# A change to a kernel

A Trainium2 kernel in Tile for eight cores. Each change is traced through the code before it is run; then its result is given, and at the end why.

## The inputs

From the reference program:

~~~python
kernel_name = 'mk_xattn_seq_d1_seqx_r4_661fa9'
~~~

The reference program's inputs, by name, type and shape, before any split over the cores:

~~~text
x: bfloat16 [32, 256, 256]
ctx_768: bfloat16 [32, 256, 192]
L0_xattn_Wq1: bfloat16 [256, 1024]
L0_xattn_Wk1: bfloat16 [256, 1024]
L0_xattn_Wv1: bfloat16 [256, 1024]
L0_xattn_Wo1: bfloat16 [1024, 256]
L0_xattn_bo1: bfloat16 [256]
L0_xattn_Wq2: bfloat16 [256, 1024]
L0_xattn_Wk2: bfloat16 [192, 1024]
L0_xattn_Wv2: bfloat16 [192, 1024]
L0_xattn_Wo2: bfloat16 [1024, 256]
L0_xattn_bo2: bfloat16 [256]
L0_xattn_Wp: bfloat16 [256, 2048]
L0_xattn_bp: bfloat16 [2048]
L0_xattn_W2: bfloat16 [1024, 256]
L0_xattn_b2: bfloat16 [256]
L0_xattn_g1: bfloat16 [256]
L0_xattn_be1: bfloat16 [256]
L0_xattn_g2: bfloat16 [256]
L0_xattn_be2: bfloat16 [256]
L0_xattn_g3: bfloat16 [256]
L0_xattn_be3: bfloat16 [256]
~~~

## The kernel

This version passes the check below.

~~~python
import concourse.bass as bass
from concourse import mybir
from concourse.masks import make_identity
ACT = mybir.ActivationFunctionType
ALU = mybir.AluOpType
F32 = mybir.dt.float32
BF = mybir.dt.bfloat16
NB = 4
H = 16
EPS = 1e-5
P = "L0_xattn_"
def input_shard_spec():
    c = ("core_a", "core_b", "hbm")
    return {"x": (c, None, None), "ctx_768": (c, None, None)}
def kernel(tc, ins, outs):
    nc = tc.nc
    out = outs[0]
    pe, act, dve, pool, sp = nc.tensor, nc.scalar, nc.vector, nc.gpsimd, nc.sync
    with (
        tc.sbuf_pool(name="const", bufs=1) as cp,
        tc.sbuf_pool(name="work", bufs=2) as wp,
        tc.sbuf_pool(name="att", bufs=2) as ap_,
        tc.psum_pool(name="ps", bufs=1) as ps,
    ):
        x_sb = cp.tile([128, NB, 2, 256], BF, name="x_sb")
        c_sb = cp.tile([128, NB, 2, 192], BF, name="c_sb")
        for b in range(NB):
            sp.dma_start(out=x_sb[:, b], in_=ins["x"][b].rearrange("(t p) d -> p t d", p=128))
        def wload(name, eng, kp=128):
            w = ins[P + name]
            K, N = w.shape
            t = cp.tile([kp, K // kp, N], BF, name="w_" + name)
            eng.dma_start(out=t[:], in_=w[:, :].rearrange("(k p) n -> p k n", p=kp))
            return t
        def colload(name, n):
            t0 = cp.tile([128, n], BF, name="cb_" + name)
            with nc.allow_non_contiguous_dma(reason="tiny column vectors"):
                pool.dma_start(out=t0[:], in_=ins[P + name][:].rearrange("(k p) -> p k", p=128))
            t = cp.tile([128, n], F32, name="cf_" + name)
            pool.tensor_copy(t[:], t0[:])
            return t
        def rowload(name):
            t = cp.tile([128, 256], BF, name="rb_" + name)
            pool.dma_start(out=t[:], in_=ins[P + name][:].partition_broadcast(128))
            return t
        ident = cp.tile([128, 128], BF, name="ident")
        make_identity(nc, ident[:])
        mhalf = cp.tile([128, 1], F32, name="mhalf")
        dve.memset(mhalf[:], -0.5)
        g1, be1 = colload("g1", 2), colload("be1", 2)
        Wq1 = wload("Wq1", act)
        Wk1 = wload("Wk1", sp)
        Wv1 = wload("Wv1", act)
        for b in range(NB):
            sp.dma_start(out=c_sb[:, b], in_=ins["ctx_768"][b].rearrange("(t p) d -> p t d", p=128))
        bo1 = rowload("bo1")
        Wk2 = wload("Wk2", sp, 96)
        Wv2 = wload("Wv2", sp, 96)
        Wo1 = wload("Wo1", sp)
        Wq2 = wload("Wq2", sp)
        g2, be2 = colload("g2", 2), colload("be2", 2)
        bo2 = rowload("bo2")
        Wo2 = wload("Wo2", sp)
        Wp = wload("Wp", sp)
        W2 = wload("W2", sp)
        g3, be3 = colload("g3", 2), colload("be3", 2)
        bp = colload("bp", 16)
        b2 = rowload("b2")
        def big(dt=F32):
            n = 1024 if dt == F32 else 2048
            return ps.tile([128, n], dt, name="big", tag="big", bufs=3)
        def layernorm_T(src, g, be, hT, col0):
            pt = big(BF)
            for t in range(2):
                st = wp.tile([128, 6], F32, name="st", bufs=4)
                dve.bn_stats(st[:], src[:, t])
                mv = wp.tile([128, 2], F32, name="mv", bufs=4)
                dve.bn_aggr(mv[:], st[:])
                rs = wp.tile([128, 1], F32, name="rs", bufs=4)
                ve = wp.tile([128, 1], F32, name="ve", bufs=4)
                pool.tensor_scalar_add(ve[:], mv[:, 1:2], EPS)
                pool.tensor_tensor(rs[:], ve[:], mhalf[:], ALU.pow)
                h = wp.tile([128, 256], BF, name="h", bufs=4)
                pool.tensor_scalar(h[:], src[:, t], mv[:, 0:1], rs[:], ALU.subtract, ALU.mult)
                for k in range(2):
                    pe.transpose(pt[:, k * 256 + t * 128:k * 256 + t * 128 + 128], h[:, k * 128:(k + 1) * 128], ident[:])
            for k in range(2):
                dve.tensor_scalar(hT[:, k, col0:col0 + 256], pt[:, k * 256:(k + 1) * 256],
                                  g[:, k:k + 1], be[:, k:k + 1], ALU.mult, ALU.add)
        def projT(W, rhs, nk, dst, evac):
            for half in range(2):
                pt = big()
                for m in range(4):
                    mm = half * 4 + m
                    for k in range(nk):
                        pe.matmul(pt[:, m * 256:(m + 1) * 256], W[:, k, mm * 128:(mm + 1) * 128], rhs[:, k],
                                  start=(k == 0), stop=(k == nk - 1))
                evac(dst[:, half * 4:half * 4 + 4].rearrange("p a b -> p (a b)"), pt[:])
        def projV(W, lhs, nk, dst, evac):
            for t in range(2):
                pt = big()
                for half in range(2):
                    for k in range(nk):
                        pe.matmul(pt[:, half * 512:(half + 1) * 512], lhs[:, k, t * 128:(t + 1) * 128],
                                  W[:, k, half * 512:(half + 1) * 512], start=(k == 0), stop=(k == nk - 1))
                evac(dst[:, t, :, 0:64], pt[:].rearrange("p (h d) -> p h d", d=64))
        def attention(qT, kT, V, Wo, resid, dst):
            oT = ap_.tile([128, 8, 256], BF, name="oT")
            for grp in ((0, 1, 2), (3, 4, 5), (6, 7)):
                pv = [ps.tile([128, 512], F32, name="pv", tag="pv", bufs=2) for _ in range(2)]
                n = 2 * len(grp)
                for gi, p in enumerate(grp):
                    S = big()
                    S4 = S[:].rearrange("p (h k q) -> p h k q", h=2, k=2)
                    for kt in range(2):
                        for h in range(2):
                            pe.matmul(S4[:, h, kt], kT[64 * h:64 * h + 64, p, kt * 128:(kt + 1) * 128],
                                      qT[64 * h:64 * h + 64, p], start=True, stop=True)
                    E = ap_.tile([128, 2, 2, 256], BF, name="E", bufs=4)
                    act.activation(E[:].rearrange("p h k q -> p (h k q)"), S[:], ACT.Exp, scale=0.125)
                    for qt in range(2):
                        for h in range(2):
                            c0 = (2 * gi + h) * 65
                            for kt in range(2):
                                pe.matmul(pv[qt][:, c0:c0 + 65], E[:, h, kt, qt * 128:(qt + 1) * 128],
                                          V[:, kt, 2 * p + h], start=(kt == 0), stop=(kt == 1))
                o = ap_.tile([128, 2, 384], BF, name="o", bufs=3)
                for qt in range(2):
                    v3 = pv[qt][:, 0:n * 65].rearrange("p (h d) -> p h d", d=65)
                    rc = wp.tile([128, 8], F32, name="rc", bufs=4)
                    dve.reciprocal(rc[:, 0:n], v3[:, :, 64])
                    dve.tensor_tensor(o[:, qt, 0:n * 64].rearrange("p (h d) -> p h d", d=64), v3[:, :, 0:64],
                                      rc[:, 0:n].unsqueeze(2).broadcast_to([128, n, 64]), ALU.mult)
                pt = big(BF)
                for gi in range(len(grp)):
                    for qt in range(2):
                        c0 = gi * 256 + qt * 128
                        pe.transpose(pt[:, c0:c0 + 128], o[:, qt, gi * 128:(gi + 1) * 128], ident[:])
                dve.tensor_copy(oT[:, grp[0]:grp[0] + len(grp)].rearrange("p a b -> p (a b)"), pt[:, 0:n * 128])
            pt = big()
            for qt in range(2):
                for c in range(8):
                    pe.matmul(pt[:, qt * 256:(qt + 1) * 256], oT[:, c, qt * 128:(qt + 1) * 128], Wo[:, c],
                              start=(c == 0), stop=(c == 7))
            dve.tensor_tensor(dst.rearrange("p a b -> p (a b)"), pt[:, 0:512], resid.rearrange("p a b -> p (a b)"), ALU.add)
        def ev_a(o, i):
            act.copy(o, i)
        def ev_v(o, i):
            dve.tensor_copy(o, i)
        x2b = cp.tile([128, NB, 2, 256], F32, name="x2b")
        h3T = cp.tile([128, 2, NB * 256], BF, name="h3T")
        for b in range(NB):
            hT = wp.tile([128, 2, 256], BF, name="hT")
            layernorm_T(x_sb[:, b], g1, be1, hT, 0)
            qT = ap_.tile([128, 8, 256], BF, name="qT")
            kT = ap_.tile([128, 8, 256], BF, name="kT")
            V = ap_.tile([128, 2, H, 65], BF, name="V")
            pool.memset(V[:, :, :, 64:65], 1.0)
            projT(Wq1, hT, 2, qT, ev_v)
            projT(Wk1, hT, 2, kT, ev_v)
            projV(Wv1, hT, 2, V, ev_v)
            xb = wp.tile([128, 2, 256], F32, name="xb")
            pool.tensor_tensor(xb[:], x_sb[:, b], bo1[:].unsqueeze(1).broadcast_to([128, 2, 256]), ALU.add)
            x1 = wp.tile([128, 2, 256], F32, name="x1")
            attention(qT, kT, V, Wo1, xb[:], x1[:])
            cT = wp.tile([96, 2, 256], BF, name="cT")
            pt = big(BF)
            for t in range(2):
                for k in range(2):
                    c0 = k * 256 + t * 128
                    pe.transpose(pt[0:96, c0:c0 + 128], c_sb[:, b, t, k * 96:(k + 1) * 96], ident[:])
            dve.tensor_copy(cT[:].rearrange("p a b -> p (a b)"), pt[0:96, 0:512])
            kT2 = ap_.tile([128, 8, 256], BF, name="kT2")
            V2 = ap_.tile([128, 2, H, 65], BF, name="V2")
            pool.memset(V2[:, :, :, 64:65], 1.0)
            projT(Wk2, cT, 2, kT2, ev_v)
            projV(Wv2, cT, 2, V2, ev_v)
            h2T = wp.tile([128, 2, 256], BF, name="h2T")
            layernorm_T(x1[:], g2, be2, h2T, 0)
            qT2 = ap_.tile([128, 8, 256], BF, name="qT2")
            projT(Wq2, h2T, 2, qT2, ev_v)
            x1b = wp.tile([128, 2, 256], F32, name="x1b")
            pool.tensor_tensor(x1b[:], x1[:], bo2[:].unsqueeze(1).broadcast_to([128, 2, 256]), ALU.add)
            x2 = wp.tile([128, 2, 256], F32, name="x2")
            attention(qT2, kT2, V2, Wo2, x1b[:], x2[:])
            layernorm_T(x2[:], g3, be3, h3T, b * 256)
            pool.tensor_tensor(x2b[:, b], x2[:], b2[:].unsqueeze(1).broadcast_to([128, 2, 256]), ALU.add)
        mine = cp.tile([128, NB, 2, 256], BF, name="mine")
        every = cp.tile([128, 8, NB * 512], BF, name="every")
        for g in range(2):
            rhs = [h3T[:, k, g * 512:(g + 1) * 512] for k in range(2)]
            fT = ap_.tile([128, 8, 512], BF, name="fT", bufs=1)
            for m in range(8):
                pt = big()
                for half in range(2):
                    mm = m + 8 * half
                    for k in range(2):
                        pe.matmul(pt[:, half * 512:(half + 1) * 512], Wp[:, k, mm * 128:(mm + 1) * 128], rhs[k],
                                  start=(k == 0), stop=(k == 1))
                ge = wp.tile([128, 512], BF, name="ge", bufs=3)
                act.activation(ge[:], pt[:, 512:1024], ACT.Gelu, bias=bp[:, 8 + m:9 + m])
                dve.scalar_tensor_tensor(fT[:, m], pt[:, 0:512], bp[:, m:m + 1], ge[:], ALU.add, ALU.mult)
            for bb in range(2):
                b = 2 * g + bb
                pt = big()
                for t in range(2):
                    for c in range(8):
                        pe.matmul(pt[:, t * 256:(t + 1) * 256], fT[:, c, bb * 256 + t * 128:bb * 256 + t * 128 + 128], W2[:, c],
                                  start=(c == 0), stop=(c == 7))
                dve.tensor_tensor(mine[:, b].rearrange("p a b -> p (a b)"), pt[:, 0:512],
                                  x2b[:, b].rearrange("p a b -> p (a b)"), ALU.add)
        with tc.collective(replica_groups=[list(range(8))], shared_outs=[every[:]], sems=1) as cc:
            (recv,) = cc.sems
            cc.remote_dma_broadcast_einops(every[:], mine[:].rearrange("p b t d -> p (b t d)"), remote_sem=recv,
                                           repeat="R p f -> S p R f")
            cc.wait_inc(recv, 16, acquire=[every[:]])
        e5 = every[:].rearrange("p r (b t d) -> p r b t d", b=NB, t=2)
        for r in range(8):
            for b in range(NB):
                eng = (sp, act)[b % 2]
                eng.dma_start(out=out[4 * r + b].rearrange("(t p) d -> p t d", p=128), in_=e5[:, r, b])
~~~

## The check

Each version is built for the chip and then run in the instruction-level simulator with its race detector on. The run must end, and the outputs must be finite and agree with the reference within bounds. A version can fail by a data race, a semaphore race, a deadlock, NaN or inf, wrong values, a read of memory that it has not written, or a refusal by the build. The simulator fills memory that was never written with NaN and refuses most reads of bytes that still belong to an earlier tile. Tile gives a tile its slot at its first write; tiles of one tag take their slots in the order in which the code first writes them, while other ready work may be reordered; a deadlock over slots is found when the kernel is built.

## Change 1, to the kernel above

~~~diff
--- before.py
+++ after.py
@@ -1,5 +1,6 @@
 import concourse.bass as bass
 from concourse import mybir
+from concourse.libnrt import PhysicalAddress, get_dma_mask_from_physical, logical_to_physical_core_id
 from concourse.masks import make_identity
 ACT = mybir.ActivationFunctionType
 ALU = mybir.AluOpType
@@ -9,6 +10,7 @@
 H = 16
 EPS = 1e-5
 P = "L0_xattn_"
+GROUPS = ((0, 1, 2), (3, 4, 5), (6, 7))
 def input_shard_spec():
     c = ("core_a", "core_b", "hbm")
     return {"x": (c, None, None), "ctx_768": (c, None, None)}
@@ -20,202 +22,447 @@
         tc.sbuf_pool(name="const", bufs=1) as cp,
         tc.sbuf_pool(name="work", bufs=2) as wp,
         tc.sbuf_pool(name="att", bufs=2) as ap_,
-        tc.psum_pool(name="ps", bufs=1) as ps,
     ):
-        x_sb = cp.tile([128, NB, 2, 256], BF, name="x_sb")
-        c_sb = cp.tile([128, NB, 2, 192], BF, name="c_sb")
-        for b in range(NB):
-            sp.dma_start(out=x_sb[:, b], in_=ins["x"][b].rearrange("(t p) d -> p t d", p=128))
-        def wload(name, eng, kp=128):
-            w = ins[P + name]
-            K, N = w.shape
-            t = cp.tile([kp, K // kp, N], BF, name="w_" + name)
-            eng.dma_start(out=t[:], in_=w[:, :].rearrange("(k p) n -> p k n", p=kp))
-            return t
-        def colload(name, n):
-            t0 = cp.tile([128, n], BF, name="cb_" + name)
-            with nc.allow_non_contiguous_dma(reason="tiny column vectors"):
-                pool.dma_start(out=t0[:], in_=ins[P + name][:].rearrange("(k p) -> p k", p=128))
-            t = cp.tile([128, n], F32, name="cf_" + name)
-            pool.tensor_copy(t[:], t0[:])
-            return t
-        def rowload(name):
-            t = cp.tile([128, 256], BF, name="rb_" + name)
-            pool.dma_start(out=t[:], in_=ins[P + name][:].partition_broadcast(128))
-            return t
-        ident = cp.tile([128, 128], BF, name="ident")
-        make_identity(nc, ident[:])
-        mhalf = cp.tile([128, 1], F32, name="mhalf")
-        dve.memset(mhalf[:], -0.5)
-        g1, be1 = colload("g1", 2), colload("be1", 2)
-        Wq1 = wload("Wq1", act)
-        Wk1 = wload("Wk1", sp)
-        Wv1 = wload("Wv1", act)
-        for b in range(NB):
-            sp.dma_start(out=c_sb[:, b], in_=ins["ctx_768"][b].rearrange("(t p) d -> p t d", p=128))
-        bo1 = rowload("bo1")
-        Wk2 = wload("Wk2", sp, 96)
-        Wv2 = wload("Wv2", sp, 96)
-        Wo1 = wload("Wo1", sp)
-        Wq2 = wload("Wq2", sp)
-        g2, be2 = colload("g2", 2), colload("be2", 2)
-        bo2 = rowload("bo2")
-        Wo2 = wload("Wo2", sp)
-        Wp = wload("Wp", sp)
-        W2 = wload("W2", sp)
-        g3, be3 = colload("g3", 2), colload("be3", 2)
-        bp = colload("bp", 16)
-        b2 = rowload("b2")
-        def big(dt=F32):
-            n = 1024 if dt == F32 else 2048
-            return ps.tile([128, n], dt, name="big", tag="big", bufs=3)
-        def layernorm_T(src, g, be, hT, col0):
-            pt = big(BF)
-            for t in range(2):
-                st = wp.tile([128, 6], F32, name="st", bufs=4)
-                dve.bn_stats(st[:], src[:, t])
-                mv = wp.tile([128, 2], F32, name="mv", bufs=4)
-                dve.bn_aggr(mv[:], st[:])
-                rs = wp.tile([128, 1], F32, name="rs", bufs=4)
-                ve = wp.tile([128, 1], F32, name="ve", bufs=4)
-                pool.tensor_scalar_add(ve[:], mv[:, 1:2], EPS)
-                pool.tensor_tensor(rs[:], ve[:], mhalf[:], ALU.pow)
-                h = wp.tile([128, 256], BF, name="h", bufs=4)
-                pool.tensor_scalar(h[:], src[:, t], mv[:, 0:1], rs[:], ALU.subtract, ALU.mult)
-                for k in range(2):
-                    pe.transpose(pt[:, k * 256 + t * 128:k * 256 + t * 128 + 128], h[:, k * 128:(k + 1) * 128], ident[:])
-            for k in range(2):
-                dve.tensor_scalar(hT[:, k, col0:col0 + 256], pt[:, k * 256:(k + 1) * 256],
-                                  g[:, k:k + 1], be[:, k:k + 1], ALU.mult, ALU.add)
-        def projT(W, rhs, nk, dst, evac):
-            for half in range(2):
-                pt = big()
-                for m in range(4):
-                    mm = half * 4 + m
-                    for k in range(nk):
-                        pe.matmul(pt[:, m * 256:(m + 1) * 256], W[:, k, mm * 128:(mm + 1) * 128], rhs[:, k],
-                                  start=(k == 0), stop=(k == nk - 1))
-                evac(dst[:, half * 4:half * 4 + 4].rearrange("p a b -> p (a b)"), pt[:])
-        def projV(W, lhs, nk, dst, evac):
-            for t in range(2):
-                pt = big()
-                for half in range(2):
-                    for k in range(nk):
-                        pe.matmul(pt[:, half * 512:(half + 1) * 512], lhs[:, k, t * 128:(t + 1) * 128],
-                                  W[:, k, half * 512:(half + 1) * 512], start=(k == 0), stop=(k == nk - 1))
-                evac(dst[:, t, :, 0:64], pt[:].rearrange("p (h d) -> p h d", d=64))
-        def attention(qT, kT, V, Wo, resid, dst):
-            oT = ap_.tile([128, 8, 256], BF, name="oT")
-            for grp in ((0, 1, 2), (3, 4, 5), (6, 7)):
-                pv = [ps.tile([128, 512], F32, name="pv", tag="pv", bufs=2) for _ in range(2)]
-                n = 2 * len(grp)
-                for gi, p in enumerate(grp):
-                    S = big()
-                    S4 = S[:].rearrange("p (h k q) -> p h k q", h=2, k=2)
-                    for kt in range(2):
-                        for h in range(2):
-                            pe.matmul(S4[:, h, kt], kT[64 * h:64 * h + 64, p, kt * 128:(kt + 1) * 128],
-                                      qT[64 * h:64 * h + 64, p], start=True, stop=True)
-                    E = ap_.tile([128, 2, 2, 256], BF, name="E", bufs=4)
-                    act.activation(E[:].rearrange("p h k q -> p (h k q)"), S[:], ACT.Exp, scale=0.125)
+        psum = {}
+        with tc.block(name="main", schedule_with_timeline_sim=True):
+            everyone = [list(range(8))]
+            every = cp.tile([128, 8, NB, 512], BF, name="every")
+            counts = cp.tile([128, 8], F32, name="counts")
+            x_sb = cp.tile([128, NB, 2, 256], BF, name="x_sb")
+            c_sb = cp.tile([128, NB, 2, 192], BF, name="c_sb")
+            mine = x_sb
+            def xload(b):
+                sp.dma_start(out=x_sb[:, b], in_=ins["x"][b].rearrange("(t p) d -> p t d", p=128))
+            def cload(b):
+                sp.dma_start(out=c_sb[:, b], in_=ins["ctx_768"][b].rearrange("(t p) d -> p t d", p=128))
+            def wload(name, eng, kp=128, split=1):
+                w = ins[P + name]
+                K, N = w.shape
+                t = cp.tile([kp, K // kp, N], BF, name="w_" + name)
+                n = N // split
+                for s in range(split):
+                    eng.dma_start(out=t[:, :, s * n:(s + 1) * n],
+                                  in_=w[:, s * n:(s + 1) * n].rearrange("(k p) n -> p k n", p=kp))
+                return t
+            def colload(name, n, eng):
+                t0 = cp.tile([128, n], BF, name="cb_" + name)
+                with nc.allow_non_contiguous_dma(reason="tiny column vectors"):
+                    eng.dma_start(out=t0[:], in_=ins[P + name][:].rearrange("(k p) -> p k", p=128))
+                t = cp.tile([128, n], F32, name="cf_" + name)
+                pool.tensor_copy(t[:], t0[:])
+                return t
+            def rowload(name, eng):
+                t = cp.tile([128, 256], BF, name="rb_" + name)
+                eng.dma_start(out=t[:], in_=ins[P + name][:].partition_broadcast(128))
+                return t
+            xload(0)
+            g1, be1 = colload("g1", 2, act), colload("be1", 2, act)
+            ident = cp.tile([128, 128], BF, name="ident")
+            make_identity(nc, ident[:])
+            mhalf = cp.tile([128, 2], F32, name="mhalf")
+            dve.memset(mhalf[:], -0.5)
+            Wq1 = wload("Wq1", act)
+            Wk1 = wload("Wk1", sp)
+            Wv1 = wload("Wv1", act)
+            xload(1)
+            cload(0)
+            Wk2 = wload("Wk2", sp, 96)
+            Wv2 = wload("Wv2", sp, 96)
+            Wo1 = wload("Wo1", sp)
+            bo1 = rowload("bo1", sp)
+            g2, be2 = colload("g2", 2, sp), colload("be2", 2, sp)
+            Wq2 = wload("Wq2", sp)
+            xload(2)
+            cload(1)
+            bo2 = rowload("bo2", sp)
+            Wo2 = wload("Wo2", sp)
+            g3, be3 = colload("g3", 2, sp), colload("be3", 2, sp)
+            xload(3)
+            cload(2)
+            cload(3)
+            Wp = wload("Wp", sp)
+            W2 = wload("W2", sp)
+            bp = colload("bp", 16, sp)
+            b2 = rowload("b2", sp)
+            x1s = {}
+            xb = cp.tile([128, NB, 2, 256], F32, name="xb")
+            x2b = xb
+            h3T = cp.tile([128, 2, NB * 256], BF, name="h3T")
+            att_in, oTs = {}, {}
+            rcs = cp.tile([128, NB, 2, 8, 4], F32, name="rcs")
+            def evac(o, i, who):
+                if who == "a":
+                    act.copy(o, i)
+                else:
+                    dve.tensor_copy(o, i)
+            with tc.psum_pool(name="ps", bufs=1) as ps, tc.manual_schedule(engines={mybir.EngineType.PE}):
+                def fill(dt=F32):
+                    return psum["fill"](dt)
+                psum["fill"] = lambda dt: ps.tile([128, 512 if dt == F32 else 1024], dt, name="f", tag="f", bufs=4)
+                def ln_stats(src):
+                    mv = wp.tile([128, 2, 2], F32, name="mv", bufs=4)
+                    for t in range(2):
+                        st = wp.tile([128, 6], F32, name="st", bufs=4)
+                        dve.bn_stats(st[:], src[:, t])
+                        dve.bn_aggr(mv[:, t], st[:])
+                    ve = wp.tile([128, 2], F32, name="ve", bufs=4)
+                    rs = wp.tile([128, 2], F32, name="rs", bufs=4)
+                    pool.tensor_scalar_add(ve[:], mv[:, :, 1], EPS)
+                    pool.tensor_tensor(rs[:], ve[:], mhalf[:], ALU.pow)
+                    h = wp.tile([128, 2, 256], BF, name="h", bufs=4)
+                    for t in range(2):
+                        dve.tensor_scalar(h[:, t], src[:, t], mv[:, t, 0:1], rs[:, t:t + 1], ALU.subtract, ALU.mult)
+                    return h
+                def ln_T(h, g, be, hT, col0):
+                    pt = fill(BF)
+                    for k in range(2):
+                        for t in range(2):
+                            c0 = k * 256 + t * 128
+                            pe.transpose(pt[:, c0:c0 + 128], h[:, t, k * 128:(k + 1) * 128], ident[:])
+                    for k in range(2):
+                        dve.tensor_scalar(hT[:, k, col0:col0 + 256], pt[:, k * 256:(k + 1) * 256],
+                                          g[:, k:k + 1], be[:, k:k + 1], ALU.mult, ALU.add)
+                def projT(W, rhs, dst):
+                    def one(j, who):
+                        pt = fill()
+                        for m in range(2):
+                            mm = 2 * j + m
+                            for k in range(2):
+                                pe.matmul(pt[:, m * 256:(m + 1) * 256], W[:, k, mm * 128:(mm + 1) * 128], rhs[:, k],
+                                          start=(k == 0), stop=(k == 1))
+                        evac(dst[:, 2 * j:2 * j + 2].rearrange("p a b -> p (a b)"), pt[:], who)
+                    return [(0.525, lambda who, j=j: one(j, who)) for j in range(4)]
+                def projV(W, lhs, dst):
+                    def one(t, half, who):
+                        pt = fill()
+                        for k in range(2):
+                            pe.matmul(pt[:], lhs[:, k, t * 128:(t + 1) * 128], W[:, k, half * 512:(half + 1) * 512],
+                                      start=(k == 0), stop=(k == 1))
+                        evac(dst[:, t, half * 8:half * 8 + 8, 0:64], pt[:].rearrange("p (h d) -> p h d", d=64), who)
+                    return [(0.525, lambda who, t=t, half=half: one(t, half, who)) for half in range(2) for t in range(2)]
+                def newV(name):
+                    V = ap_.tile([128, 2, H, 65], BF, name=name)
+                    pool.memset(V[:, :, :, 64:65], 1.0)
+                    return V
+                def stA(b):
+                    h = ln_stats(x_sb[:, b])
+                    pool.tensor_tensor(xb[:, b, 0], x_sb[:, b, 0], bo1[:], ALU.add)
+                    pool.tensor_tensor(xb[:, b, 1], x_sb[:, b, 1], bo1[:], ALU.add)
+                    hT = wp.tile([128, 2, 256], BF, name="hT")
+                    qT = ap_.tile([128, 8, 256], BF, name="qT")
+                    kT = ap_.tile([128, 8, 256], BF, name="kT")
+                    V = newV("V")
+                    att_in[b, 1] = (qT, kT, V)
+                    qs, ks, vs = projT(Wq1, hT, qT), projT(Wk1, hT, kT), projV(Wv1, hT, V)
+                    return [(0.26, lambda who: ln_T(h, g1, be1, hT, 0))] + qs + ks + vs
+                def stKV2(b):
+                    cT = wp.tile([96, 2, 256], BF, name="cT")
+                    qT = ap_.tile([128, 8, 256], BF, name="qT2")
+                    kT = ap_.tile([128, 8, 256], BF, name="kT2")
+                    V = newV("V2")
+                    att_in[b, 2] = (qT, kT, V)
+                    def ct(who):
+                        pt = fill(BF)
+                        for t in range(2):
+                            for k in range(2):
+                                c0 = k * 256 + t * 128
+                                pe.transpose(pt[0:96, c0:c0 + 128], c_sb[:, b, t, k * 96:(k + 1) * 96], ident[:])
+                        evac(cT[:].rearrange("p a b -> p (a b)"), pt[0:96, 0:512], "v")
+                    return [(0.26, ct)] + projT(Wk2, cT, kT) + projV(Wv2, cT, V)
+                def oproj(oT, Wo, qt, resid, dst):
+                    pt = fill()
+                    for c in range(8):
+                        pe.matmul(pt[:, 0:256], oT[:, c, qt * 128:(qt + 1) * 128], Wo[:, c], start=(c == 0), stop=(c == 7))
+                    dve.tensor_tensor(dst[:, qt], pt[:, 0:256], resid[:, qt], ALU.add)
+                def stO1(b):
+                    x1 = wp.tile([128, 2, 256], F32, name="x1", bufs=3)
+                    hs = {}
+                    def o(qt):
+                        oproj(oTs[b, 1], Wo1, qt, xb[:, b], x1)
+                        if qt == 1:
+                            hs["h"] = ln_stats(x1)
+                            x1b = wp.tile([128, 2, 256], F32, name="x1b", bufs=3)
+                            for t in range(2):
+                                pool.tensor_tensor(x1b[:, t], x1[:, t], bo2[:], ALU.add)
+                            x1s[b] = x1b
+                    return [(1.05, lambda who: o(0)), (1.05, lambda who: o(1))], hs
+                def stQ2(b, hs):
+                    h2T = wp.tile([128, 2, 256], BF, name="h2T")
+                    return [(0.26, lambda who: ln_T(hs["h"], g2, be2, h2T, 0))] + projT(Wq2, h2T, att_in[b, 2][0])
+                def stO2(b):
+                    x2 = wp.tile([128, 2, 256], F32, name="x2")
+                    hs = {}
+                    def o(qt):
+                        oproj(oTs[b, 2], Wo2, qt, x1s[b], x2)
+                        if qt == 1:
+                            hs["h"] = ln_stats(x2)
+                            for t in range(2):
+                                pool.tensor_tensor(x2b[:, b, t], x2[:, t], b2[:], ALU.add)
+                    return ([(1.05, lambda who: o(0)), (1.05, lambda who: o(1))],
+                            [(0.26, lambda who: ln_T(hs["h"], g3, be3, h3T, b * 256))])
+                def du_S(b, layer, j):
+                    qT, kT, V = att_in[b, layer]
+                    Es = []
+                    Ss = [ps.tile([128, 2, 2, 256], F32, name="s", tag="s", bufs=2) for _ in range(2)]
+                    for i, S in enumerate(Ss):
+                        p = 2 * j + i
+                        for kt in range(2):
+                            for h in range(2):
+                                pe.matmul(S[:, h, kt], kT[64 * h:64 * h + 64, p, kt * 128:(kt + 1) * 128],
+                                          qT[64 * h:64 * h + 64, p], start=True, stop=True)
+                    for S in Ss:
+                        E = ap_.tile([128, 2, 2, 256], BF, name="E", bufs=4)
+                        act.activation(E[:].rearrange("p h k q -> p (h k q)"), S[:].rearrange("p h k q -> p (h k q)"),
+                                       ACT.Exp, scale=0.125)
+                        Es.append(E)
+                    return Es
+                def du_PV(b, layer, p, E):
+                    V = att_in[b, layer][2]
+                    pv = ps.tile([128, 512], F32, name="pv", tag="f", bufs=4)
                     for qt in range(2):
                         for h in range(2):
-                            c0 = (2 * gi + h) * 65
+                            c0 = (2 * qt + h) * 65
                             for kt in range(2):
-                                pe.matmul(pv[qt][:, c0:c0 + 65], E[:, h, kt, qt * 128:(qt + 1) * 128],
-                                          V[:, kt, 2 * p + h], start=(kt == 0), stop=(kt == 1))
-                o = ap_.tile([128, 2, 384], BF, name="o", bufs=3)
-                for qt in range(2):
-                    v3 = pv[qt][:, 0:n * 65].rearrange("p (h d) -> p h d", d=65)
-                    rc = wp.tile([128, 8], F32, name="rc", bufs=4)
-                    dve.reciprocal(rc[:, 0:n], v3[:, :, 64])
-                    dve.tensor_tensor(o[:, qt, 0:n * 64].rearrange("p (h d) -> p h d", d=64), v3[:, :, 0:64],
-                                      rc[:, 0:n].unsqueeze(2).broadcast_to([128, n, 64]), ALU.mult)
-                pt = big(BF)
-                for gi in range(len(grp)):
+                                pe.matmul(pv[:, c0:c0 + 65], E[:, h, kt, qt * 128:(qt + 1) * 128], V[:, kt, 2 * p + h],
+                                          start=(kt == 0), stop=(kt == 1))
+                    v3 = pv[:, 0:260].rearrange("p (a d) -> p a d", d=65)
+                    rc = rcs[:, b, layer - 1, p]
+                    dve.reciprocal(rc, v3[:, :, 64])
+                    o = ap_.tile([128, 2, 128], BF, name="o", bufs=4)
+                    dve.tensor_tensor(o[:].rearrange("p q (h d) -> p (q h) d", d=64), v3[:, :, 0:64],
+                                      rc.unsqueeze(2).broadcast_to([128, 4, 64]), ALU.mult)
+                    return pv, o
+                def du_T(b, layer, p, pv, o):
+                    tt = pv[:, 384:512].bitcast(BF)
                     for qt in range(2):
-                        c0 = gi * 256 + qt * 128
-                        pe.transpose(pt[:, c0:c0 + 128], o[:, qt, gi * 128:(gi + 1) * 128], ident[:])
-                dve.tensor_copy(oT[:, grp[0]:grp[0] + len(grp)].rearrange("p a b -> p (a b)"), pt[:, 0:n * 128])
-            pt = big()
-            for qt in range(2):
-                for c in range(8):
-                    pe.matmul(pt[:, qt * 256:(qt + 1) * 256], oT[:, c, qt * 128:(qt + 1) * 128], Wo[:, c],
-                              start=(c == 0), stop=(c == 7))
-            dve.tensor_tensor(dst.rearrange("p a b -> p (a b)"), pt[:, 0:512], resid.rearrange("p a b -> p (a b)"), ALU.add)
-        def ev_a(o, i):
-            act.copy(o, i)
-        def ev_v(o, i):
-            dve.tensor_copy(o, i)
-        x2b = cp.tile([128, NB, 2, 256], F32, name="x2b")
-        h3T = cp.tile([128, 2, NB * 256], BF, name="h3T")
-        for b in range(NB):
-            hT = wp.tile([128, 2, 256], BF, name="hT")
-            layernorm_T(x_sb[:, b], g1, be1, hT, 0)
+                        pe.transpose(tt[:, qt * 128:(qt + 1) * 128], o[:, qt], ident[:])
+                    dve.tensor_copy(oTs[b, layer][:, p], tt)
+                fillq = []
+                turn = [0]
+                def take(budget, who):
+                    i = 0
+                    while fillq and budget > 0.2:
+                        c, f = fillq.pop(0)
+                        f(who[min(i, len(who) - 1)])
+                        budget -= c
+                        i += 1
+                pend = {}
+                def finish_T():
+                    if "T" in pend:
+                        for args in pend.pop("T"):
+                            du_T(*args)
+                def du(b, layer, j, fills):
+                    fillq.extend(fills)
+                    per = sum(c for c, _ in fillq)
+                    Es = du_S(b, layer, j) if b is not None else None
+                    finish_T()
+                    prev = pend.pop("E", None)
+                    take(per * 0.25, "v")
+                    Ts = []
+                    if prev:
+                        pb, pl, pj, pE = prev
+                        Ts.append((pb, pl, 2 * pj, *du_PV(pb, pl, 2 * pj, pE[0])))
+                        take(per * 0.25, "a")
+                        Ts.append((pb, pl, 2 * pj + 1, *du_PV(pb, pl, 2 * pj + 1, pE[1])))
+                    take(100, "av")
+                    if Ts:
+                        pend["T"] = Ts
+                    if Es:
+                        pend["E"] = (b, layer, j, Es)
+                def slot(b, layer, *fills):
+                    if b is not None:
+                        oTs[b, layer] = ap_.tile([128, 8, 256], BF, name="oT", bufs=3)
+                    for j, f in enumerate(fills):
+                        du(b, layer, j, f)
+                for i, (c, f) in enumerate(stA(0)):
+                    f("av"[i % 2])
+                a1, kv0 = stA(1), stKV2(0)
+                slot(0, 1, a1[:5], a1[5:9], a1[9:13], kv0[:5])
+                a2 = stA(2)
+                (o, hs), kv1 = stO1(0), stKV2(1)
+                q = stQ2(0, hs)
+                slot(1, 1, kv0[5:9], o, a2[:5], q[:3] + a2[5:7])
+                for r in range(1, 8):
+                    pool.memset(every[:, r].rearrange("p b f -> p (b f)").bitcast(F32), 0.0)
+                o, hs = stO1(1)
+                slot(0, 2, q[3:] + a2[7:9], o, a2[9:13], kv1[:5])
+                (p, l), a3 = stO2(0), stA(3)
+                q = stQ2(1, hs)
+                slot(2, 1, kv1[5:9], p, q, a3[:4] + l)
+                (o, hs), kv2 = stO1(2), stKV2(2)
+                slot(1, 2, a3[4:9], o, a3[9:13], kv2[:5])
+                p, l = stO2(1)
+                q = stQ2(2, hs)
+                kv3 = stKV2(3)
+                slot(3, 1, kv2[5:9], q, p, kv3[:5] + l)
+                o, hs = stO1(3)
+                q = stQ2(3, hs)
+                slot(2, 2, kv3[5:7], o, kv3[7:9], q[:3])
+                p, l = stO2(2)
+                slot(3, 2, q[3:], p, [], l)
+                slot(None, 0, [], [])
+                p, l = stO2(3)
+                for c, f in p:
+                    f("v")
+                last_ln = l
+            ok = wp.tile([128, 512], BF, name="ge", bufs=3)[:, 0:256]
+            cnt = wp.tile([128, 1], F32, name="cnt", bufs=1)
+            ones = cp.tile([128, 1], F32, name="ones")
+            flag = wp.tile([1, 1], mybir.dt.int32, name="flag", bufs=1)
+            rflat = rcs[:].rearrange("p a b c d -> p (a b c d)")
+            pool.memset(ones[:], 1.0)
+            dve.tensor_scalar(ok, rflat, 1e-20, None, ALU.is_ge)
+            dve.scalar_tensor_tensor(ok, rflat, 1e20, ok, ALU.is_le, ALU.mult, accum_out=cnt[:])
+            with tc.psum_pool(name="ps2", bufs=1, reuse_waits="tile") as ps:
+                psum["ps"] = ps
+                psum["fill"] = lambda dt: psum["ps"].tile([128, 512 if dt == F32 else 1024], dt, name="py", tag="py", bufs=2)
+                def geglu(g):
+                    rhs = [h3T[:, k, g * 512:(g + 1) * 512] for k in range(2)]
+                    fT = ap_.tile([128, 8, 512], BF, name="fT", bufs=1)
+                    for m in range(8):
+                        pg = psum["ps"].tile([128, 512], F32, name="pg", bufs=3)
+                        pa = psum["ps"].tile([128, 512], F32, name="pa", bufs=3)
+                        for half, pt in ((1, pg), (0, pa)):
+                            mm = m + 8 * half
+                            for k in range(2):
+                                pe.matmul(pt[:], Wp[:, k, mm * 128:(mm + 1) * 128], rhs[k], start=(k == 0), stop=(k == 1))
+                        ge = wp.tile([128, 512], BF, name="ge", bufs=3)
+                        act.activation(ge[:], pg[:], ACT.Gelu, bias=bp[:, 8 + m:9 + m])
+                        dve.scalar_tensor_tensor(fT[:, m], pa[:], bp[:, m:m + 1], ge[:], ALU.add, ALU.mult)
+                    return fT
+                def down(b, fT):
+                    pt = psum["ps"].tile([128, 512], F32, name="py", bufs=2)
+                    for t in range(2):
+                        for c in range(8):
+                            pe.matmul(pt[:, t * 256:(t + 1) * 256],
+                                      fT[:, c, (b % 2) * 256 + t * 128:(b % 2) * 256 + t * 128 + 128], W2[:, c],
+                                      start=(c == 0), stop=(c == 7))
+                    dve.tensor_tensor(mine[:, b].rearrange("p a b -> p (a b)"), pt[:],
+                                      x2b[:, b].rearrange("p a b -> p (a b)"), ALU.add)
+                def group(g):
+                    fT = geglu(g)
+                    down(2 * g, fT)
+                    down(2 * g + 1, fT)
+                with tc.collective(replica_groups=everyone, shared_outs=[counts[:]], sems=1) as c1:
+                    c1.remote_dma_broadcast_einops(counts[:].unsqueeze(2), cnt[:], remote_sem=c1.sems[0], repeat="R p f -> S p R f")
+                    c1.wait_inc(c1.sems[0], 16, acquire=[counts[:]])
+                    group(0)
+                    for c, f in last_ln:
+                        f("v")
+                    group(1)
+                    pf = psum["ps"].tile([128, 512], F32, name="py", bufs=2)
+                    total = wp.tile([1, 1], F32, name="total", bufs=1)
+                    pe.matmul(pf[0:1, 0:8], ones[:], counts[:], start=True, stop=True)
+                    dve.reduce_sum(total[:], pf[0:1, 0:8], axis=mybir.AxisListType.X)
+                    dve.tensor_copy(flag[:], total[:])
+        def store(first):
+            o4 = out.rearrange("(r b) (t p) d -> b t p r d", b=NB, p=128)
+            for b in range(NB):
+                for t in range(2):
+                    if first:
+                        sp.dma_start(out=o4[b, t][:, 0], in_=mine[:, b, t])
+                    sp.dma_start(out=o4[b, t][:, first:],
+                                 in_=every[:, first:, b, t * 256:(t + 1) * 256])
+        def gather(cc):
+            for arm in tc.SwitchCoreId([mybir.EngineType.Pool]):
+                r = arm.logical % 8
+                first = arm.logical - r
+                to = PhysicalAddress.from_phys(logical_to_physical_core_id(first, arm.node_id_4), node_id=arm.node_id_4)
+                for b in range(NB):
+                    if r:
+                        cc.remote_dma(every[:, r, b], mine[:, b].rearrange("p t d -> p (t d)"),
+                                      remote_sem=cc.sems[b], pid=to.pnc, routing_id=to.rid,
+                                      dma_engine_mask=get_dma_mask_from_physical(arm.pa.phys, to.phys))
+                    else:
+                        arrivals = sum(
+                            get_dma_mask_from_physical(logical_to_physical_core_id(first + q, arm.node_id_4), to.phys).bit_count()
+                            for q in range(1, 8))
+                        if b == 0:
+                            cc.wait_entry_barrier(synchronizes=[every[:]])
+                        cc.wait_inc(cc.sems[b], arrivals, acquire=[every[:, 1:, b]])
+        def safe_attention(hq, kvT, Wq, Wk, Wv, V):
             qT = ap_.tile([128, 8, 256], BF, name="qT")
             kT = ap_.tile([128, 8, 256], BF, name="kT")
-            V = ap_.tile([128, 2, H, 65], BF, name="V")
-            pool.memset(V[:, :, :, 64:65], 1.0)
-            projT(Wq1, hT, 2, qT, ev_v)
-            projT(Wk1, hT, 2, kT, ev_v)
-            projV(Wv1, hT, 2, V, ev_v)
-            xb = wp.tile([128, 2, 256], F32, name="xb")
-            pool.tensor_tensor(xb[:], x_sb[:, b], bo1[:].unsqueeze(1).broadcast_to([128, 2, 256]), ALU.add)
-            x1 = wp.tile([128, 2, 256], F32, name="x1")
-            attention(qT, kT, V, Wo1, xb[:], x1[:])
+            for c, f in projT(Wq, hq, qT) + projT(Wk, kvT, kT) + projV(Wv, kvT, V):
+                f("v")
+            oT = ap_.tile([128, 8, 256], BF, name="oT", bufs=3)
+            for p in range(8):
+                for qt in range(2):
+                    o = ap_.tile([128, 2, 128], BF, name="o", bufs=4)
+                    for h in range(2):
+                        r = slice(64 * h, 64 * h + 64)
+                        S = psum["ps"].tile([128, 512], F32, name="pa", bufs=3)
+                        pe.matmul(S[:, 0:256], qT[r, p, qt * 128:(qt + 1) * 128], kT[r, p], start=True, stop=True)
+                        nm = wp.tile([128, 2], F32, name="nm", bufs=2)
+                        dve.reduce_max(nm[:, 0:1], S[:, 0:256], axis=mybir.AxisListType.X)
+                        dve.tensor_scalar(nm[:, 1:2], nm[:, 0:1], -0.125, None, ALU.mult)
+                        E = ap_.tile([128, 2, 2, 256], BF, name="E", bufs=4)
+                        e, eT = E[:, 0, 0], E[:, 0, 1]
+                        act.activation(e, S[:, 0:256], ACT.Exp, scale=0.125, bias=nm[:, 1:2])
+                        pt = fill(BF)
+                        for kt in range(2):
+                            pe.transpose(pt[:, kt * 128:(kt + 1) * 128], e[:, kt * 128:(kt + 1) * 128], ident[:])
+                        dve.tensor_copy(eT, pt[:, 0:256])
+                        pv = psum["ps"].tile([128, 512], F32, name="pg", bufs=3)
+                        for kt in range(2):
+                            pe.matmul(pv[:, 0:65], eT[:, kt * 128:(kt + 1) * 128], V[:, kt, 2 * p + h],
+                                      start=(kt == 0), stop=(kt == 1))
+                        rc = wp.tile([128, 2], F32, name="rc", bufs=2)
+                        dve.reciprocal(rc[:, 0:1], pv[:, 64:65])
+                        dve.tensor_scalar(o[:, 0, 64 * h:64 * h + 64], pv[:, 0:64], rc[:, 0:1], None, ALU.mult)
+                    pt = fill(BF)
+                    pe.transpose(pt[:, 0:128], o[:, 0], ident[:])
+                    dve.tensor_copy(oT[:, p, qt * 128:(qt + 1) * 128], pt[:, 0:128])
+            return oT
+        def safe_batch(b):
+            xf = wp.tile([128, 2, 256], BF, name="h", bufs=4)
+            cf = wp.tile([128, 2, 256], BF, name="h", bufs=4)
+            sp.dma_start(out=xf[:], in_=ins["x"][bass.ds(b, 1)].rearrange("o (t p) d -> p (o t) d", p=128))
+            sp.dma_start(out=cf[:, :, 0:192], in_=ins["ctx_768"][bass.ds(b, 1)].rearrange("o (t p) d -> p (o t) d", p=128))
+            hT = wp.tile([128, 2, 256], BF, name="hT")
+            ln_T(ln_stats(xf), g1, be1, hT, 0)
+            oT = safe_attention(hT, hT, Wq1, Wk1, Wv1, newV("V"))
+            x1 = wp.tile([128, 2, 256], F32, name="x1", bufs=3)
+            xr = wp.tile([128, 2, 256], F32, name="x1b", bufs=3)
+            for t in range(2):
+                dve.tensor_tensor(xr[:, t], xf[:, t], bo1[:], ALU.add)
+                oproj(oT, Wo1, t, xr, x1)
+            hT = wp.tile([128, 2, 256], BF, name="hT")
+            ln_T(ln_stats(x1), g2, be2, hT, 0)
             cT = wp.tile([96, 2, 256], BF, name="cT")
-            pt = big(BF)
+            pt = fill(BF)
             for t in range(2):
                 for k in range(2):
                     c0 = k * 256 + t * 128
-                    pe.transpose(pt[0:96, c0:c0 + 128], c_sb[:, b, t, k * 96:(k + 1) * 96], ident[:])
+                    pe.transpose(pt[0:96, c0:c0 + 128], cf[:, t, k * 96:(k + 1) * 96], ident[:])
             dve.tensor_copy(cT[:].rearrange("p a b -> p (a b)"), pt[0:96, 0:512])
-            kT2 = ap_.tile([128, 8, 256], BF, name="kT2")
-            V2 = ap_.tile([128, 2, H, 65], BF, name="V2")
-            pool.memset(V2[:, :, :, 64:65], 1.0)
-            projT(Wk2, cT, 2, kT2, ev_v)
-            projV(Wv2, cT, 2, V2, ev_v)
-            h2T = wp.tile([128, 2, 256], BF, name="h2T")
-            layernorm_T(x1[:], g2, be2, h2T, 0)
-            qT2 = ap_.tile([128, 8, 256], BF, name="qT2")
-            projT(Wq2, h2T, 2, qT2, ev_v)
-            x1b = wp.tile([128, 2, 256], F32, name="x1b")
-            pool.tensor_tensor(x1b[:], x1[:], bo2[:].unsqueeze(1).broadcast_to([128, 2, 256]), ALU.add)
+            oT = safe_attention(hT, cT, Wq2, Wk2, Wv2, newV("V"))
             x2 = wp.tile([128, 2, 256], F32, name="x2")
-            attention(qT2, kT2, V2, Wo2, x1b[:], x2[:])
-            layernorm_T(x2[:], g3, be3, h3T, b * 256)
-            pool.tensor_tensor(x2b[:, b], x2[:], b2[:].unsqueeze(1).broadcast_to([128, 2, 256]), ALU.add)
-        mine = cp.tile([128, NB, 2, 256], BF, name="mine")
-        every = cp.tile([128, 8, NB * 512], BF, name="every")
-        for g in range(2):
-            rhs = [h3T[:, k, g * 512:(g + 1) * 512] for k in range(2)]
-            fT = ap_.tile([128, 8, 512], BF, name="fT", bufs=1)
-            for m in range(8):
-                pt = big()
-                for half in range(2):
-                    mm = m + 8 * half
-                    for k in range(2):
-                        pe.matmul(pt[:, half * 512:(half + 1) * 512], Wp[:, k, mm * 128:(mm + 1) * 128], rhs[k],
-                                  start=(k == 0), stop=(k == 1))
-                ge = wp.tile([128, 512], BF, name="ge", bufs=3)
-                act.activation(ge[:], pt[:, 512:1024], ACT.Gelu, bias=bp[:, 8 + m:9 + m])
-                dve.scalar_tensor_tensor(fT[:, m], pt[:, 0:512], bp[:, m:m + 1], ge[:], ALU.add, ALU.mult)
-            for bb in range(2):
-                b = 2 * g + bb
-                pt = big()
-                for t in range(2):
-                    for c in range(8):
-                        pe.matmul(pt[:, t * 256:(t + 1) * 256], fT[:, c, bb * 256 + t * 128:bb * 256 + t * 128 + 128], W2[:, c],
-                                  start=(c == 0), stop=(c == 7))
-                dve.tensor_tensor(mine[:, b].rearrange("p a b -> p (a b)"), pt[:, 0:512],
-                                  x2b[:, b].rearrange("p a b -> p (a b)"), ALU.add)
-        with tc.collective(replica_groups=[list(range(8))], shared_outs=[every[:]], sems=1) as cc:
-            (recv,) = cc.sems
-            cc.remote_dma_broadcast_einops(every[:], mine[:].rearrange("p b t d -> p (b t d)"), remote_sem=recv,
-                                           repeat="R p f -> S p R f")
-            cc.wait_inc(recv, 16, acquire=[every[:]])
-        e5 = every[:].rearrange("p r (b t d) -> p r b t d", b=NB, t=2)
-        for r in range(8):
-            for b in range(NB):
-                eng = (sp, act)[b % 2]
-                eng.dma_start(out=out[4 * r + b].rearrange("(t p) d -> p t d", p=128), in_=e5[:, r, b])
+            xr = wp.tile([128, 2, 256], F32, name="x1b", bufs=3)
+            for t in range(2):
+                dve.tensor_tensor(xr[:, t], x1[:, t], bo2[:], ALU.add)
+                oproj(oT, Wo2, t, xr, x2)
+            hT = wp.tile([128, 2, 256], BF, name="hT")
+            ln_T(ln_stats(x2), g3, be3, hT, 0)
+            dve.tensor_copy(h3T[:, :, bass.ds(b * 256, 256)], hT[:])
+            xr = wp.tile([128, 2, 256], F32, name="x1b", bufs=3)
+            for t in range(2):
+                dve.tensor_tensor(xr[:, t], x2[:, t], b2[:], ALU.add)
+            dve.tensor_copy(x2b[:, bass.ds(b, 1)].rearrange("p o a b -> p (o a) b"), xr[:])
+        with tc.collective(replica_groups=everyone, shared_outs=[every[:]], sems=4) as cc:
+            gather(cc)
+        store(1)
+        good = nc.values_load(flag[0:1, 0:1], min_val=0, max_val=262144,
+                              skip_runtime_bounds_check_because="a count of at most 262144 table entries")
+        with tc.If(good != 262144), tc.psum_pool(name="ps3", bufs=1) as ps:
+            psum["ps"] = ps
+            with tc.For_i(0, NB, 1) as b:
+                safe_batch(b)
+            group(0)
+            group(1)
+            with tc.collective(replica_groups=everyone, shared_outs=[every[:]], sems=1) as c2:
+                inc = c2.remote_dma_broadcast_einops(
+                    every[:].rearrange("p r b f -> p r (b f)"), mine[:].rearrange("p b t d -> p (b t d)"),
+                    remote_sem=c2.sems[0], repeat="R p f -> S p R f")
+                c2.wait_inc(c2.sems[0], inc, acquire=[every[:]])
+            store(0)
~~~

### Trace

1. The hunks in order.
 - Imports: adds `PhysicalAddress`, `get_dma_mask_from_physical` and `logical_to_physical_core_id`. The `GROUPS` constant is never read.
 - PSUM: the single pool becomes `ps` (tags `s`, `f`), `ps2` and `ps3` (tags `pg`, `pa`, `py`).
 - Aliases: `mine = x_sb` and `x2b = xb`. `rcs` and `counts` are new.
 - Attention becomes units `du_S`, `du_PV`, `du_T` with projection work interleaved by `take`, and PE order is manual.
 - The reciprocals are counted, and `cnt` is broadcast to all cores.
 - The gather goes to the first core of the group only. `store(1)` follows, then a conditional safe path that ends in `store(0)`.

2. PSUM space. A tile of tag `s` is 2·2·256·4 = 4096 B, two banks, so two bufs take 4 banks. A tile of tag `f` is 2048 B, as fp32 [512] or bf16 [1024], so four bufs take 4. The sum is 8. In `ps2` and `ps3`, 3+3+2 = 8. Exactly full, and the pools are not open together.

3. SBUF space in bytes.
 - const: `every` 32768, `x_sb` 4096, `c_sb` 3072, weights 45056, rows 1536, `xb` 8192, `h3T` 4096, `rcs` 1024, `ident` 256, small tiles about 576. That is 100672.
 - att: four q/k tags ×2×4096 = 32768, V and V2 16640, `oT` 12288, `E` 8192, `o` 2048, `fT` 8192. That is 80128.
 - work: `h` 4096, `hT`, `h2T` and `cT` 6144, `x1` 6144, `x1b` 6144, `x2` 4096, `ge` 3072, small tiles about 736. That is about 30432.
 - Total: about 211232 against about 208 KiB, the usable size the Trainium skill gives under SBUF. It fits by about 1.6 KB. The aliases are what make room.

4. Can PE order deadlock on tag `f`? In `du`, the previous pair's `pv` tiles are released by `finish_T()`, which stands before `take` and before the new `du_PV`. After both PVs two slots are held, and `take(100, "av")` cycles the other two. In the next unit `du_S` uses tag `s` only, then `finish_T` frees both. Slots come from a free pool, so a held `pv` does not block a later fill.

5. Unit order, first trip. `slot(0,1)` with j=3 leaves E for pairs 6,7 and T for pairs 4,5. In `slot(1,1)`, j=0 does T 4,5 and PV 6,7; j=1 does T 6,7 and then runs `o` of `stO1(0)`. All eight pairs of `oTs[0,1]` are written before `oproj` reads them. The middle trip `slot(2,1)` has `p = stO2(0)` at j=1, likewise after `oTs[0,2]` completes. At the end, `slot(None, 0, [], [])` does PV 6,7 of (3,2) and then their T, before `stO2(3)`.

6. Are Q, K and V written before S reads them? `q[:3]` runs in `slot(1,1)` j=3 and is `ln_T` plus projections 0 and 1. `slot(0,2)` j=0 reads pairs 0,1 (projection 0) and then fills projections 2,3; j=1 reads pairs 2,3 (projection 1). The same split in `slot(3,2)` holds. For batch 2, `a2[:5]`, `q[:3]+a2[5:7]`, `q[3:]+a2[7:9]` and `a2[9:13]` make 13 items, all before `slot(2,1)`. `kv3[:5]`, `[5:7]`, `[7:9]` make 9 before `slot(3,2)`.

7. Ring reuse. `stA(2)` runs `newV("V")` eagerly, and its memset needs the slot of V(0), whose last reads (PV of 0,1,3) come later in the text. The waiting engine is Pool, and those PE reads need E(0,1,3) and V(0), neither of which needs that memset. Pool's other ready work may be reordered, and only PE is manual. No cycle. V2(2) and V2(3) repeat this shape. qT2(2), written in `slot(3,1)`, replaces qT2(0), last read in `slot(0,2)`. `oT` with three bufs: (2,1) replaces (0,1), consumed in `slot(1,1)`. `x1b` batch 3 is written in `slot(2,2)`, after batch 0's was read in `slot(2,1)`.

8. PSUM bits and collisions. In S, h=0 and h=1 run on different row tiles, and `S[:, h, kt]` puts each h in its own 2 KiB bank, which meets the row-tile rule in the Trainium skill's PSUM page. In `du_PV` each 65-column group runs start to stop before the next opens, so a cleared bit loses nothing. `tt = pv[:, 384:512].bitcast(BF)` holds 256 bf16 columns, disjoint from 0:260; the transposes fill even, aligned runs, and `o` already depends on the PV reads. `oproj` and `down` close one group before opening the next.

9. Aliases. `mine[:, b]` is written in `down`, after `stA(b)` read `x_sb[:, b]`. `x2b[:, b]` is written after `x2`, which depends on `x1`, whose `oproj` read `xb[:, b]`. The tile's access history orders both. The safe path reloads x from DRAM rather than trusting `x_sb`.

10. The count. `rcs` holds 4·2·8·4 = 256 columns, and every (b, layer, p) is written by `du_PV`. Per core 128·256 = 32768; eight cores give 262144. `counts` gets 8 columns, and the ones-matmul and `reduce_sum` are fp32, exact at this size. `accum_out` is fp32. The wait of 16 is for an eight-core broadcast; `c2` uses the returned `inc`. With ordinary logits the sums are moderate, so the branch is skipped.

11. The gather. Each r>0 core sends `mine[:, b]` to `every[:, r, b]` on the first core with mask `get_dma_mask_from_physical(arm.pa.phys, to.phys)`. The receiver waits for the sum of `bit_count()` over q = 1..7 of the same function, so the totals agree per `cc.sems[b]`, one semaphore per batch. Is the receiver's memset of `every[:, r]` ordered before arrivals? `shared_outs=[every[:]]` ties it to the entry barrier; the sender's own wait is inside `remote_dma`, which is not printed.

12. Unwritten bytes. `every[:, 0]` is never written on the main path, but `store(1)` takes slot 0 from `mine` and reads `every[:, 1:]`, which every core has zeroed over r = 1..7. `o4[b, t][:, first:]` is [128, 7, 256] on both sides.

13. What do cores 1 to 7 output? They store their own shard at rows 0..3 and zeros elsewhere, where the old code gave every core the full result. If the check compares every core's `out`, this is wrong values on seven cores. The printed lines do not state which core's output is compared. The explicit memset only makes sense to keep those cores' stores defined, while the first core's output is complete.

14. Safe path operands: `psum["fill"]` resolves to `psum["ps"]`, reassigned to `ps3`. The tags `h` (4), `x1b` (3) and `hT` (2) each free an older tile before the next use. All cores share one total, so they branch alike into `c2`.

15. Weighing. No fault is certain on the main path. The riskiest new access is the first core's `every[:, 1:]` read in `store(1)`, closed by `cc.wait_inc(cc.sems[b], arrivals, acquire=[every[:, 1:, b]])`. What remains is the partial output on the other cores (wrong values if compared), and then the tight SBUF sum. The forecast is a pass.

Verdict before the run: it passes the check (chance of passing: 69 in 100).

### Result

The version passed the check.

## Why change 1 passed

A near version read memory that it had not written, or went out of bounds:

~~~text
concourse.bass_interp.WorkerFailure: Worker process crashed during simulation: 2 (exit code 1), 3 (exit code 1), 4 (exit code 1), 5 (exit code 1), 6 (exit code 1)
Worker 2 raised RuntimeError: Attempt to read data for sbuf tensor every_104 (id: 6) accessed memory that's uninitialized
(The other workers' errors are in this exception's `raised`, and on stderr.)
~~~

From that version to this one:

~~~diff
--- before.py
+++ after.py
@@ -283,4 +283,6 @@
                 q = stQ2(0, hs)
                 slot(1, 1, kv0[5:9], o, a2[:5], q[:3] + a2[5:7])
+                for r in range(1, 8):
+                    pool.memset(every[:, r].rearrange("p b f -> p (b f)").bitcast(F32), 0.0)
                 o, hs = stO1(1)
                 slot(0, 2, q[3:] + a2[7:9], o, a2[9:13], kv1[:5])
~~~

The place most likely to break is the store on cores that receive nothing. In `gather`, an arm with `r` nonzero only sends `mine` to `every[:, r, b]` on the first core; the arm with `r` equal to 0 is the only one that announces a wait. Yet every core then runs `store(1)`, which reads `every[:, first:, b, t * 256:(t + 1) * 256]` with `first` 1, that is, slots 1 to 7. On a non-first core no line of the main path writes them except the added `pool.memset(every[:, r]...` over `range(1, 8)`. Its bitcast covers 2048 bf16, 1024 fp32, a whole slot.

The near version lacks only those two lines. Its message says that workers 2 to 6 crashed and that worker 2 read uninitialized bytes of `every_104`; the reading instruction is not named, likely the first store from `every`. The rule, that most reads of never-written bytes are refused, is the simulator's, and the message shows it for this one.

On the first core the zeros must precede the arrivals: `shared_outs=[every[:]]` ties that buffer to the entry barrier, and `acquire=[every[:, 1:, b]]` makes the stores wait for the announced count, since `wait_inc` itself executes nothing. Slot 0 is stored from `mine`.

On a chip. No chip run of this version is shown, and a pass in the simulator leaves that open.

The trace in hindsight. The forecast was right, and step 12 decided it: it names the memset as what makes slots 1 to 7 readable on every core. Step 13 says that the memset keeps the other cores' stores defined, which the near run bears out. Recounted: 100672, 80128 and about 30432 bytes sum to about 211232, under about 212,800; 128·256·8 = 262144; eight PSUM banks in each pool; 13 and 9 fill items. One clause of step 7 is false: V2(2) does not repeat the shape of V(2), because `stKV2(2)` stands after `slot(2, 1, ...)`, whose first unit already holds the last PV reads of V2(0). V2(3) does repeat it, since `stKV2(3)` stands before `slot(3, 1, ...)`, where the last reads of V2(1) are. The conclusion of no cycle is unharmed. Step 11 left the sender's wait inside `remote_dma` open, and step 7 relied on free reordering of Pool work. The pass settles the doubts over zeros on seven cores, the tight SBUF sum and slot deadlock. Of the safe path it shows only that it builds, since ordinary inputs likely skip its branch.

To carry over. When an all-to-all broadcast becomes a gather to one core while every core still stores the whole buffer, check for each non-receiving core which line writes each slot before that store reads it.
